# A change to a kernel

A Trainium2 kernel in raw Bass. Each change is traced through the code before it is run; then its result is given, and at the end why.

## The inputs

From the reference program:

~~~python
kernel_name = 'mk_prb_d1_jaxref_r4_a33c2a'
~~~

The reference program's inputs, by name, type and shape:

~~~text
L0_attn_x: float32 [4, 2048, 256]
L0_attn_wq1: float32 [128, 128]
L0_attn_bq1: float32 [128]
L0_attn_wk1: float32 [128, 128]
L0_attn_bk1: float32 [128]
L0_attn_wv1: float32 [128, 128]
L0_attn_bv1: float32 [128]
L0_attn_wo1: float32 [128, 128]
L0_attn_bo1: float32 [128]
L0_attn_wq2: float32 [128, 128]
L0_attn_bq2: float32 [128]
L0_attn_wk2: float32 [128, 128]
L0_attn_bk2: float32 [128]
L0_attn_wv2: float32 [128, 128]
L0_attn_bv2: float32 [128]
L0_attn_wo2: float32 [128, 128]
L0_attn_bo2: float32 [128]
L0_attn_g1: float32 [128]
L0_attn_be1: float32 [128]
L0_attn_g2: float32 [128]
L0_attn_be2: float32 [128]
L0_attn_w_ff1: float32 [1024, 256]
L0_attn_b_ff1: float32 [1024]
L0_attn_w_ff2: float32 [256, 1024]
L0_attn_b_ff2: float32 [256]
L0_attn_g_ff: float32 [256]
L0_attn_be_ff: float32 [256]
L0_ffn_W1: float32 [256, 1024]
L0_ffn_b1: float32 [1024]
L0_ffn_W2: float32 [1024, 256]
L0_ffn_b2: float32 [256]
~~~

## The kernel

This version passes the check below. Parts that the changes do not touch are left out, as marked.

~~~python
import numpy as np
import concourse.bass as bass
from concourse import mybir
from contextlib import ExitStack, contextmanager
B, S, D = 4, 2048, 256
DH = D // 2
HEADS, DK = 8, 16
FF = 1024
EPS = 1e-5
ALPHA, BETA = 0.1, 0.1
P = 128
TILES = S // P
CHUNK = 512
CHUNKS = S // CHUNK
CT = CHUNK // P
GROUPS = 2
GH = HEADS // GROUPS
ROW = P // GH
HB = FF // P
SLOT = 1024
SUM_LIMIT = 1e30
GROW = 64.0
K_PART = [0, 0, 1]
# ... lines 24 to 27 left out
PAIRS = HEADS // 2
# ... lines 29 to 40 left out
SAMPLE = 16
MAX_TILES = SLOT // (HEADS * SAMPLE)
MAX_USES = {"sample": TILES * HEADS * SAMPLE // SLOT, "all": HEADS * TILES * 2}
# ... lines 44 to 50 left out
HALF_TOK = HT * P
HALVES = TILES // HT
X_GROW, Y_GROW, W_GROW = 8.0, 4.0, 64.0
# ... lines 54 to 61 left out
class Semaphores:
    def __init__(self, new):
# ... lines 64 to 66 left out
        self.work_made = new("work_made")
        self.work_read = new("work_read")
# ... lines 69 to 73 left out
        self.k_out = new("k_out")
# ... lines 75 to 95 left out
        self.yt_made = new("yt_made")
        self.yt_saved = new("yt_saved")
        self.ff_read = new("ff_read")
        self.back_in = new("back_in")
        self.o_ready = new("o_ready")
        self.stored = new("stored")
        self.step = new("dve_steps")
class Steps:
    def __init__(self, eng, sem):
        self.eng, self.sem, self.base, self.n = eng, sem, 0, 0
# ... lines 106 to 108 left out
    def settle(self, wait=None):
        (wait or self.eng.wait_ge)(*(() if wait is None else (self.eng,)), self.sem, self.base + self.n)
    @contextmanager
    def over(self, times, per):
        base, n = self.base, self.n
        with self.eng.Fori(0, times) as i:
            self.base = base + i * per
            yield i
# ... lines 117 to 123 stand in the diff
        for a in range(2):
            k = self.take(2)
            if a == 1:
                self.branch[0]["turn"] = self.take(1)
# ... lines 128 to 134 stand in the diff
        self.n += k
        return self.n - k
def build(nc, x, packed, w_ff, w_ffn, out):
# ... lines 138 to 141 left out
    with ctx:
# ... lines 143 to 158 left out
        wo = c("wo").rearrange("p (a g n) -> p a g n", a=2, g=GROUPS)
        ident = c("ident")
# ... lines 161 to 167 left out
        slot = [ctx.enter_context(nc.psum_tensor(f"slot{i}", [P, SLOT], f32)) for i in range(4)]
        def sem(name):
            return ctx.enter_context(nc.semaphore(name))
# ... lines 171 to 175 left out
        def hold(eng, semaphore, value):
            eng.wait_ge(semaphore, value)
            eng.sem_inc(held, 1)
# ... lines 179 to 187 left out
        def fast_programs():
# ... lines 189 to 193 left out
            k_st = sb("k_st", [P, PAIRS, S], f16)
            q_st = sb("q_st", [P, PAIRS, S], f16)
            wf_parts = sb("wf_parts", [P, 2, 4 * SLOT], f16)
            w_parts = sb("w_parts", [P, 2, 4 * SLOT], f16)
            att = sb("att", [P, 2, CHUNK])
# ... lines 199 to 206 left out
            negmax = sb("negmax", [P, HEADS, TILES])
# ... lines 208 to 219 left out
            w1_hi, w1_lo = (w_parts[:, i, 0:2 * FF].rearrange("p (k n) -> p k n", k=2) for i in range(2))
            w2_hi, w2_lo = (w_parts[:, i, 2 * FF:4 * FF].rearrange("p (m n) -> p m n", m=HB) for i in range(2))
# ... lines 222 to 228 stand in the diff
            yt_parts = area[:, 0:SLOT].bitcast(f16).rearrange("p (i n) -> p i n", i=2)
            yt_hi, yt_lo = yt_parts[:, 0], yt_parts[:, 1]
# ... lines 231 to 234 left out
            k_parts = p_half[:, 0:PARTS * S].rearrange("p (i s) -> p i s", i=PARTS)
# ... lines 236 to 242 stand in the diff
            work_made = sem("work_made")
            work_read = sem("work_read")
# ... lines 245 to 249 left out
            k_out = sem("k_out")
# ... lines 251 to 254 left out
            stack_in = [sem(f"stack_in_{g}") for g in range(GROUPS)]
            k_first_in = [sem(f"k_first_in_{g}") for g in range(GROUPS)]
# ... lines 257 to 272 left out
            wf_split = sem("wf_split")
            raw_in = sem("raw_in")
            w_split = sem("w_split")
# ... lines 276 to 284 left out
            yt_made = sem("yt_made")
            yt_rounded = sem("yt_rounded")
            yt_saved = sem("yt_saved")
            ff_read = sem("ff_read")
            back_in = sem("back_in")
            o_ready = sem("o_ready")
# ... lines 291 to 296 left out
            def fill(eng, a, g, stack, parts, which, landed):
                pairs = slice(GH // 2 * g, GH // 2 * (g + 1))
                for half in range(2):
                    for r, part in enumerate(parts):
                        src = part_dram[a, which, part, DK * GH * g:DK * GH * (g + 1), :]\
                            .rearrange("(n h d) s -> h d n s", h=2, d=DK)[half]
                        at = HALF * half + DK * r
                        eng.dma_start(stack[at:at + DK, pairs, :], src).then_inc(landed[g], 16)
                    if which:
                        at = HALF * half + STACK
                        eng.dma_start(stack[at:at + 2, pairs, :], m_dram[a, :, GH * g + half:GH * (g + 1):2, :])\
                            .then_inc(landed[g], 16)
            def sync_program(sp):
# ... lines 310 to 312 left out
                def prologue(b):
                    for a in range(2):
                        br = 2 * b + a
# ... lines 316 to 327 stand in the diff
                    sp.dma_start(second[:, i % 2], src).then_inc(second_in[i % 2], 16)
# ... lines 329 to 358 left out
                sp.sem_inc(stored, 16)
                sp.sem_inc(second_out, 32)
                load_x(0)
                sp.dma_start(con[:, :], packed).then_inc(consts_in, 16)
                sp.dma_start(w_raw, w_ffn).then_inc(raw_in, 16)
                sp.dma_start(wf_raw, w_ff).then_inc(wf_in, 16)
                sp.wait_ge(ones_made, 1)
                for pair in range(PAIRS):
                    for half in range(2):
                        at = HALF * half + STACK
                        sp.dma_start(k_st[at:at + 2, pair, :], k_ones).then_inc(ones_out, 16)
# ... lines 370 to 372 left out
            def pool_program(pool):
                def spilled(br):
                    hold(pool, k_out, 16 * (br + 1) + 16)
                    hold(pool, q_out, 16 * (br + 1) + 16)
# ... lines 377 to 389 stand in the diff
                    for g in range(GROUPS):
                        hold(pool, pv_done, TILES * (UNITS2 * b + CHUNKS * (g + 1)) + 2)
                        fill(pool, 1, g, k_st, K_PART, 0, stack_in)
                        fill(pool, 1, g, q_st, Q_PART, 1, stack_in)
                def first_y(b, cc):
                    n = CHUNKS * b + cc
                    y4 = resid[:, CT * cc:CT * (cc + 1), :]
                    pool.wait_ge(y_normal, n + 1)
                    pool.tensor_tensor(y4, y4, rows("gamma", CT), ALU.mult).then_inc(y_scaled, 1)
                    pool.wait_ge(y_scaled, n + 1)
                    pool.tensor_tensor(y4, y4, rows("beta", CT), ALU.add).then_inc(y_ready, 1)
                def nets(b):
                    for cc in range(CHUNKS):
                        for m in range(HB):
# ... lines 404 to 426 stand in the diff
                pool.memset(k_ones, GROW * GROW).then_inc(ones_made, 1)
# ... lines 428 to 430 left out
                pool.tensor_scalar(b1_grown[:, :], c("b1"), X_GROW * W_GROW, None, ALU.mult).then_inc(bias_grown, 1)
                pool.tensor_scalar(bf_grown[:, :], c("b_ff1"), Y_GROW * W_GROW, None, ALU.mult).then_inc(bias_grown, 1)
# ... lines 433 to 439 stand in the diff
                    for j in range(4):
                        k, tok = j // 2, slice((j % 2) * SLOT, (j % 2 + 1) * SLOT)
                        if k == 0:
                            copy(j, xt[0][:, tok])
                        act.wait_ge(work_made, b * order.uses + j + 1)
                        act.activation(xt_hi[:, k, tok], slot[j][:, :], ACT.Identity, scale=X_GROW).then_inc(act_saved, 1)
                    for a in range(2):
                        br = 2 * b + a
                        at = order.branch[a]
                        for which, (parts, first) in enumerate(((k_parts, at["k"]), (q_parts, at["q"]))):
# ... lines 450 to 452 left out
                            act.wait_ge(q_out if which else k_out, 16 * (br + 1))
                            for i in range(2):
                                act.wait_ge(work_made, b * order.uses + first + i + 1)
                                act.activation(parts[:, 0, i * SLOT:(i + 1) * SLOT], slot[(first + i) % 4][:, :], ACT.Identity,
                                               bias=bqk[:, 2 * a + which:2 * a + which + 1]).then_inc(first_part, 1)
# ... lines 458 to 463 stand in the diff
                                     lambda flat: flat.rearrange("p (t n) -> p t n", t=8)).then_inc(act_saved, 1)
                def first(b):
                    act.wait_ge(raw_in, 16)
# ... lines 467 to 472 stand in the diff
                def attention(b):
                    for n in range(UNITS2 * STEPS):
                        act.wait_ge(scores_made, UNITS2 * STEPS * b + n + 1)
# ... lines 476 to 486 stand in the diff
                        for m in range(HB):
                            bank = slot[m // 2 % 2][:, (m % 2) * CHUNK:(m % 2 + 1) * CHUNK]
                            act.wait_ge(hid_made, HB * n + m + 1)
                            act.wait_ge(hid_ready, HB * n + m + 1)
# ... lines 491 to 507 stand in the diff
                act.sem_inc(q_out, 16)
                act.wait_ge(consts_in, 16)
                batches(act, first, middle, last)
            def vector_program(dve):
# ... lines 512 to 573 left out
                def add_projection(b, n):
# ... lines 575 to 582 left out
                    dve.tensor_tensor(part, side.rearrange("p (t n) -> p t n", t=CT), part, ALU.add).then_inc(out_read, 1)
                def hidden_half(b, i, k):
                    n = HB * (HALVES * b + i) + k
                    bank = side[:, (k % 2) * HALF_TOK:(k % 2 + 1) * HALF_TOK]
                    dve.wait_ge(hid2_made, n + 1)
                    dve.tensor_scalar(hid_one[:, :], bank, b1_grown[:, k:k + 1], 0.0, ALU.add, ALU.max).then_inc(hid2_read, 1)
# ... lines 589 to 591 left out
                    dve.tensor_tensor(hid_lo[:, k, :], hid_one[:, :], hid_hi[:, k, :], ALU.subtract).then_inc(hid2_ready, 1)
# ... lines 593 to 602 left out
                def first_y(b, cc):
                    n = CHUNKS * b + cc
# ... lines 605 to 614 stand in the diff
                    dve.wait_ge(stored, 16 * (n + 1))
                    dve.wait_ge(net_done, n + 2)
# ... lines 617 to 623 stand in the diff
                    step(dve.tensor_tensor(o4, o4, rows("gamma_ff", CT), ALU.mult))
                    step.settle()
                    dve.wait_ge(back_in, 16 * (n + 1))
                    dve.tensor_tensor(o4, o4, x4, ALU.add).then_inc(o_ready, 1)
                    dve.wait_ge(o_ready, n + 2)
                def prologue(b, before=None):
                    w0 = b * order.uses
                    def made(j):
                        dve.wait_ge(work_made, w0 + j + 1)
                    def pass_on(use):
                        dve.wait_ge(act_saved, ACT_USES * b + use + 1)
                        dve.sem_inc(work_read, 1)
                    def low_part(j):
                        k, tok = j // 2, slice((j % 2) * SLOT, (j % 2 + 1) * SLOT)
                        dve.wait_ge(act_saved, ACT_USES * b + j + 1)
                        dve.scalar_tensor_tensor(xt_lo[:, k, tok], slot[j][:, :], X_GROW, xt_hi[:, k, tok], ALU.mult, ALU.subtract)\
                            .then_inc(work_read, 1)
                    def turn(a):
                        place = order.branch[a]["turn"]
                        made(place)
                        src = slot[place % 4][:, 0:P]
                        if a == 1 or not isinstance(b, int):
                            dve.wait_ge(m_out, 16 * (2 * b + a))
                        step(dve.tensor_scalar(negmax_t[:, 0, :], src, GROW ** -2, None, ALU.mult))
                        step.settle()
                        dve.scalar_tensor_tensor(negmax_t[:, 1, :], src, GROW ** -2, negmax_t[:, 0, :], ALU.mult, ALU.subtract)\
                            .then_inc(negmax_parts, 1)
                        dve.wait_ge(negmax_parts, 2 * b + a + 1)
                        dve.sem_inc(work_read, 1)
# ... lines 653 to 664 left out
                    for a in range(2):
                        br = 2 * b + a
# ... lines 667 to 670 left out
                        def split(which, parts, first, halves=range(2)):
                            for i in halves:
                                lo, hi = i * SLOT, (i + 1) * SLOT
                                dve.wait_ge(first_part, 4 * br + 2 * which + i + 1)
                                dve.scalar_tensor_tensor(parts[:, 1, lo:hi], slot[(first + i) % 4][:, :], bqk[:, 2 * a + which:2 * a + which + 1],
                                                         parts[:, 0, lo:hi], ALU.add, ALU.subtract).then_inc(parts_ready, 1)
                                dve.wait_ge(parts_ready, 4 * br + 2 * which + i + 1)
                                dve.sem_inc(work_read, 1)
# ... lines 679 to 684 left out
                        dve.tensor_tensor(k_diag[:, :, :], k_parts[:, 0:1, 0:S:S // SAMPLE].broadcast_to([P, HEADS, SAMPLE]),
                                          c("own").rearrange("p (h n) -> p h n", n=1).broadcast_to([P, HEADS, SAMPLE]),
                                          ALU.mult).then_inc(diag_ready, 1)
# ... lines 688 to 693 stand in the diff
                                pass_on(ACT_HOLT + i)
                        split(1, q_parts, at["q"])
                        for i in range(2):
                            pass_on(ACT_VALUES[a] + i)
# ... lines 698 to 703 stand in the diff
                                              slot[(at["max"] + i) % 4][:, :].rearrange("p (t h k) -> p t h k", h=HEADS, k=SAMPLE),
                                              AX.X, ALU.max, negate=True).then_inc(work_read, 1)
# ... lines 706 to 718 left out
                def attention(b, next_norm):
                    for n in range(UNITS2):
# ... lines 721 to 742 left out
                        else:
# ... lines 744 to 757 left out
                            if not next_norm and n in NORM_UNITS:
                                i_ = NORM_UNITS.index(n)
                                lo = i_ % 2 * 2 * FF
                                weights_fine(((4 + i_, (w_parts, wf_parts)[i_ // 2][:, 0, lo:lo + 2 * FF],
                                               (W1_LIMIT, W2_LIMIT, WF1_LIMIT, W2_LIMIT)[i_]),))
                            if n in Y_UNITS:
# ... lines 764 to 775 stand in the diff
                    prologue(b + 1, b)
                    nets(b)
                def last(b):
# ... lines 779 to 781 left out
                    invert(0)
# ... lines 783 to 794 stand in the diff
                dve.wait_ge(consts_in, 16)
                dve.tensor_scalar(c("wqk"), c("wqk"), GROW, None, ALU.mult).then_inc(grown, 1)
                dve.tensor_scalar(c("bqk"), c("bqk"), GROW, None, ALU.mult).then_inc(grown, 1)
                dve.wait_ge(grown, 2)
# ... lines 799 to 807 stand in the diff
                last(B - 1)
# ... lines 809 to 812 left out
                dve.tensor_reduce(least[:, :], slot[0][0:1, 0:P], AX.X, ALU.min).then_inc(added, 1)
# ... lines 814 to 819 stand in the diff
                    pe.wait_ge(att_ready, u + 1)
                    if n == UNITS2 - 1:
                        pe.wait_ge(net2_read, HT * HALVES * (b + 1))
                    elif n % 2:
                        pe.wait_ge(hid2_read, HB * (HALVES * b + i) + 4)
# ... lines 825 to 831 stand in the diff
                    if k == 4 and i > 0:
                        pe.wait_ge(out_read, UNITS2 * b + 2 * i)
                    elif k > 0:
                        pe.wait_ge(hid2_read, HB * h + k)
                    elif i > 0:
                        pe.wait_ge(net2_read, HT * h)
                    bank = side[:, (k % 2) * HALF_TOK:(k % 2 + 1) * HALF_TOK]
# ... lines 839 to 845 stand in the diff
                    t, first = k // 4, 2 * (k % 4)
                    if k == 0:
                        pe.wait_ge(hid2_read, HB * (h + 1))
                    if k == 4:
                        pe.wait_ge(out_read, UNITS2 * b + 2 * i + 1)
                    for m in (first, first + 1):
# ... lines 852 to 861 stand in the diff
                        pe.wait_ge(work_read, w0 + j + 1)
                    def transpose8(j, src):
# ... lines 864 to 874 stand in the diff
                        if j == 3 and before is not None:
                            out_projection(before, UNITS2 - 1)
                            pe.wait_ge(out_read, UNITS2 * b)
                        transpose8(j, lambda t: xn[:, 8 * (j % 2) + t, (j // 2) * DH:(j // 2 + 1) * DH])
                    for a in range(2):
                        br = 2 * b + a
                        at = order.branch[a]
                        def project(which, first):
                            for i in range(2):
# ... lines 884 to 887 left out
                                mm.then_inc(work_made, 1)
# ... lines 889 to 895 stand in the diff
                                bank = slot[j % 4][:, (k % 2) * CHUNK:(k % 2 + 1) * CHUNK]
                                if k == 0:
                                    free(at["state"])
# ... lines 899 to 901 left out
                                if k == 1:
                                    pe.sem_inc(work_made, 1)
# ... lines 904 to 913 left out
                                if k % 2:
                                    mm.then_inc(work_made, 1)
                        project(1, at["q"])
                        for i in range(2):
                            free(at["v"] + i)
                            for t in range(8):
# ... lines 920 to 930 stand in the diff
                            free(at["max"] + i)
                            for t in range(MAX_TILES):
                                tok = slice((MAX_TILES * i + t) * P, (MAX_TILES * i + t + 1) * P)
                                cols = slice(t * HEADS * SAMPLE, (t + 1) * HEADS * SAMPLE)
# ... lines 935 to 943 stand in the diff
                        if kt == 0 and c_ == 0:
                            hold(pe, stack_in[g], 16 * ((K_LOADS + 2 * Q_LOADS) * b + (Q_LOADS, K_LOADS + 2 * Q_LOADS)[a]))
                            if a == 0:
                                hold(pe, k_first_in[g], 16 * K_LOADS * (b + 1))
# ... lines 948 to 953 stand in the diff
                                               q_st[rows_, pair, c_ * CHUNK:(c_ + 1) * CHUNK], start=True, stop=True)
                            mm.then_inc(scores_made, 1)
                    scores(0, 0)
                    for unit, (a, g, c_) in enumerate(UNIT_LIST):
                        u = UNITS2 * b + unit
                        net_kts = FIRST_NET_KTS if unit == 0 else NET_KTS
                        for kt in range(TILES):
# ... lines 961 to 964 left out
                            if kt in net_kts:
                                (second_out_part if unit % 2 else second_hidden)(b, unit // 2, net_kts.index(kt))
                            if kt == PROJECTION_KT and unit > 0:
# ... lines 968 to 973 stand in the diff
                                mm = pe.matmul(o_bank[ROW * j:ROW * j + DK + 1, :], v_sb[:, a, kt, GH * g + j, :],
# ... lines 975 to 999 stand in the diff
                                    mm = pe.matmul(slot[m // 2 % 2][:, (m % 2) * CHUNK:(m % 2 + 1) * CHUNK], w[:, k, m * P:(m + 1) * P],
                                                   src[:, k * CHUNK:(k + 1) * CHUNK], start=(r + k == 0), stop=(r == 2 and k == 1))
# ... lines 1002 to 1008 stand in the diff
                                for r, (src, w) in enumerate(((h_hi, wf2_hi), (h_hi, wf2_lo), (h_lo, wf2_hi))):
                                    mm = pe.matmul(bank[:, t * D:(t + 1) * D], src[:, m, t * P:(t + 1) * P], w[:, m, :],
                                                   start=(m == 0 and r == 0), stop=(m == HB - 1 and r == 2))
                        mm.then_inc(net_done, 1)
# ... lines 1013 to 1028 stand in the diff
                pe.wait_ge(consts_in, 16)
                batches(pe, first, middle, last)
                pe.wait_ge(added, 2)
                pe.transpose(slot[0][0:1, 0:P], all_fine[:, :], ident).then_inc(checked, 1)
            return sync_program, pool_program, scalar_program, vector_program, tensor_program
        def general_programs():
# ... lines 1035 to 1043 left out
            att = xt
# ... lines 1045 to 1048 left out
            k_st = nc.alloc_sbuf_tensor_at("k_st_all", [P, PAIRS, S], f32r, offset=stacks_at)
            q_st = nc.alloc_sbuf_tensor_at("q_st_all", [P, PAIRS, S], f32r, offset=stacks_at + PAIRS * S * 4)
            scratch = over("scratch_all", [P, SLOT])
            negmax = over("negmax_all", [P, HEADS, TILES])
# ... lines 1053 to 1062 left out
            def raw(ap):
# ... lines 1064 to 1066 left out
            nets = stacks[:, 0].rearrange("p h s -> p (h s)")
# ... lines 1068 to 1084 left out
            order = Order(MAX_USES["all"])
# ... lines 1086 to 1095 left out
            def sync_program(sp):
# ... lines 1097 to 1101 left out
                def prologue(b):
                    for a in range(2):
                        br = 2 * b + a
                        for which, (parts, out) in enumerate(((k_parts, s.k_out), (q_parts, s.q_out))):
                            hold(sp, s.parts_ready, 4 * br + 2 * which + 2)
                            sp.dma_start(part_dram[a, which].rearrange("i p s -> p i s"), raw(parts)).then_inc(out, 16)
                        hold(sp, s.negmax_parts, br + 1)
                        sp.dma_start(m_dram[a].rearrange("i h (t n) -> (h t) i n", t=TILES), raw(negmax_t)).then_inc(s.m_out, 16)
# ... lines 1110 to 1142 left out
            def pool_program(pool):
# ... lines 1144 to 1150 left out
                def fill(a, g, stack, parts, which):
                    pairs = slice(GH // 2 * g, GH // 2 * (g + 1))
                    for half in range(2):
                        for r, part in enumerate(parts):
                            src = part_dram[a, which, part, DK * GH * g:DK * GH * (g + 1), :]\
                                .rearrange("(n h d) s -> h d n s", h=2, d=DK)[half]
                            at = HALF * half + DK * r
                            pool.dma_start(raw(stack[at:at + DK, pairs, :]), src).then_inc(s.stack_in[g], 16)
                        at = HALF * half + STACK
                        src = m_dram[a, :, GH * g + half:GH * (g + 1):2, :] if which else ones_dram[:, 0:GH // 2, :]
                        pool.dma_start(raw(stack[at:at + 2, pairs, :]), src).then_inc(s.stack_in[g], 16)
# ... lines 1162 to 1170 left out
                def prologue(b):
                    first_q(b)
                    fill_k(0, 0)
                    for cc in range(CHUNKS):
                        second_net(b, cc)
                    fill_k(0, 1)
                    fill_q(0, 1)
                    residual(b)
# ... lines 1179 to 1313 left out
                    def turn(a):
                        place = order.branch[a]["turn"]
                        made(place)
                        src = slot[place % 4][:, 0:P]
                        if a == 1 or not isinstance(b, int):
                            dve.wait_ge(s.m_out, 16 * (2 * b + a))
                        step(dve.tensor_scalar(negmax_t[:, 0, :], src, GROW ** -2, None, ALU.mult))
                        step.settle()
                        dve.scalar_tensor_tensor(negmax_t[:, 1, :], src, GROW ** -2, raw(negmax_t[:, 0, :]), ALU.mult, ALU.subtract)\
                            .then_inc(s.negmax_parts, 1)
                        dve.wait_ge(s.negmax_parts, 2 * b + a + 1)
                        dve.sem_inc(s.work_read, 1)
# ... lines 1326 to 1414 left out
                def first_y(b, cc, y4=y4):
                    n = CHUNKS * b + cc
                    srcs = [resid[:, ds(cc * CT + t, 1), a * DH:(a + 1) * DH].rearrange("p t n -> p (t n)")
                            for t in range(CT) for a in range(2)]
                    normalise(srcs, [y4[:, t, a * DH:(a + 1) * DH] for t in range(CT) for a in range(2)])
                    step(dve.tensor_tensor(y4, y4, rows("gamma", CT), ALU.mult))
                    step.settle()
                    dve.tensor_tensor(y4, y4, rows("beta", CT), ALU.add).then_inc(s.y_ready, 1)
                    dve.wait_ge(s.y_ready, n + 2)
# ... lines 1424 to 1481 left out
                    def free(j):
                        pe.wait_ge(s.work_read, w0 + j + 1)
# ... lines 1484 to 1487 left out
                    def turn(a):
                        at = order.branch[a]
                        pe.wait_ge(s.work_read, w0 + at["max"] + MAX_USES["all"] + 4)
                        free(at["turn"])
                        pe.transpose(slot[at["turn"] % 4][:, 0:P], negmax[:, :, :].rearrange("p h t -> p (h t)"), ident).then_inc(s.work_made, 1)
# ... lines 1493 to 1589 left out
                def transpose_y(n, y, bank, read):
                    pe.wait_ge(s.y_ready, n + 2)
                    pe.wait_ge(s.ff_read, read)
                    for k in range(2):
                        for t in range(CT):
                            mm = pe.transpose(bank[:, k * CHUNK + t * P:k * CHUNK + (t + 1) * P], y[:, t, k * P:(k + 1) * P], ident)
                    mm.then_inc(s.yt_made, 1)
# ... lines 1597 to 1732 left out
    wo = np.zeros((GH, ROW, 2, GROUPS, DH), np.float32)
# ... lines 1734 to 1766 left out
~~~

## The check

Each version is built for the chip and then run in the instruction-level simulator with its race detector on. The run must end, and the outputs must be finite and agree with the reference within bounds. A version can fail by a data race, a semaphore race, a deadlock, NaN or inf, wrong values, a read of memory that it has not written, or a refusal by the build. The simulator fills memory that was never written with NaN and refuses most reads of bytes that still belong to an earlier tile.

## Change 1, to the kernel above

~~~diff
--- before.py
+++ after.py
@@ -117,7 +117,7 @@
             assert self.n == n + per, (self.n - n, per)
         self.base, self.n = base, n + times * per
 class Order:
-    def __init__(self, max_uses):
+    def __init__(self, max_uses, y=False):
         self.n = 0
         self.turn = self.take(4)
         self.branch = []
@@ -128,7 +128,7 @@
             state = self.take(1) if a == 0 else None
             holt = self.take(2) if a == 0 else None
             self.branch.append(dict(k=k, state=state, holt=holt, q=self.take(2), v=self.take(2),
-                                    back=self.take(2) if a == 0 else None,
+                                    back=self.take(2) if a == 0 else None, y=self.take(1) if a and y else None,
                                     max=self.take(max_uses), turn=self.take(1) if a else None))
         self.uses = self.n
     def take(self, k):
@@ -222,7 +222,7 @@
             wf1_hi, wf1_lo = (wf_parts[:, i, 0:2 * FF].rearrange("p (k n) -> p k n", k=2) for i in range(2))
             wf2_hi, wf2_lo = (wf_parts[:, i, 2 * FF:4 * FF].rearrange("p (m n) -> p m n", m=HB) for i in range(2))
             wf_raw = resid[:, :, :].rearrange("p t n -> p (t n)")
-            w_raw = q_st[:, :, :].rearrange("p h s -> p (h s)").bitcast(f32)
+            w_raw = wf_parts[:, :, :].rearrange("p i n -> p (i n)").bitcast(f32)
             hid_flat = hid_parts[:, :, :, :].rearrange("p i m n -> p (i m n)")
             k_ones = hid_flat[0:2, 0:S]
             xt = area[:, 0:S], area[:, S:2 * S]
@@ -236,7 +236,7 @@
             q_parts = p_half[:, PARTS * S:2 * PARTS * S].rearrange("p (i s) -> p i s", i=PARTS)
             h_hi, h_lo = (p_half[:, i * HB * CHUNK:(i + 1) * HB * CHUNK].rearrange("p (m n) -> p m n", m=HB) for i in range(2))
             o_bank, side = slot[3][:, 0:CHUNK], slot[3][:, CHUNK:]
-            order = Order(MAX_USES["sample"])
+            order = Order(MAX_USES["sample"], True)
             x_in = [sem(f"x_in_{cc}") for cc in range(CHUNKS)]
             xn_ready = sem("xn_ready")
             xn_used = sem("xn_used")
@@ -316,12 +316,12 @@
                         for which, (parts, out_sem) in enumerate(((k_parts, k_out), (q_parts, q_out))):
                             hold(sp, parts_ready, 4 * br + 2 * which + 2)
                             sp.dma_start(part_dram[a, which].rearrange("i p s -> p i s"), parts).then_inc(out_sem, 16)
+                        if a == 1:
+                            hold(sp, k_out, 16 * br + 16)
+                            for g in range(GROUPS):
+                                fill(sp, 0, g, k_st, K_PART, 0, k_first_in)
                         hold(sp, negmax_parts, br + 1)
                         sp.dma_start(m_dram[a].rearrange("i h (t n) -> (h t) i n", t=TILES), negmax_t[:, :, :]).then_inc(m_out, 16)
-                        if a == 0:
-                            hold(sp, k_out, 16 * (br + 1) + 16)
-                            for g in range(GROUPS):
-                                fill(sp, 0, g, k_st, K_PART, 0, k_first_in)
                 def load_half(b, i):
                     hold(sp, second_out, 16 * (HALVES * b + max(i, 1) + 1))
                     src = x_v[ds(b, 1), :, HT * i:HT * (i + 1), :].rearrange("b p t d -> p (b t) d")
@@ -377,13 +377,11 @@
                     hold(pool, m_out, 16 * (br + 1))
                 def prologue(b):
                     spilled(2 * b)
-                    if isinstance(b, int):
-                        pool.wait_ge(w_split, 2)
                     for g in range(GROUPS):
                         fill(pool, 0, g, q_st, Q_PART, 1, stack_in)
                 def residual(b):
                     hold(pool, work_read, b * order.uses + order.branch[0]["back"] + 2 + 4)
-                    pool.wait_ge(ff_read, CHUNKS * b + 1)
+                    pool.wait_ge(ff_read, CHUNKS * b + 2)
                     pool.tensor_tensor(resid[:, :, :], xn[:, :, :], rows("bo", TILES), ALU.add).then_inc(xn_used, 1)
                 def refill(b):
                     spilled(2 * b + 1)
@@ -404,23 +402,23 @@
                             n = HB * (CHUNKS * b + cc) + m
                             pool.wait_ge(hid_read, n + 1 + 4)
                             pool.tensor_tensor(h_lo[:, m, :], h_one[:, m % 2, :], h_hi[:, m, :], ALU.subtract).then_inc(hid_ready, 1)
-                        if cc + 2 < CHUNKS:
-                            first_y(b, cc + 2)
+                        if cc == 0:
+                            first_y(b, CHUNKS - 1)
                 def first(b):
                     prologue(b)
                     pool.wait_ge(wf_split, 2)
                     residual(b)
                 def middle(b):
                     refill(b)
-                    first_y(b, 0)
-                    first_y(b, 1)
+                    for cc in range(CHUNKS - 1):
+                        first_y(b, cc)
                     prologue(b + 1)
                     nets(b)
                     residual(b + 1)
                 def last(b):
                     refill(b)
-                    first_y(b, 0)
-                    first_y(b, 1)
+                    for cc in range(CHUNKS - 1):
+                        first_y(b, cc)
                     nets(b)
                 pool.sem_inc(y_ready, 1)
                 pool.sem_inc(hid_ready, 2)
@@ -433,7 +431,7 @@
                 pool.wait_ge(ones_out, 16 * HEADS)
                 batches(pool, first, middle, last)
             def scalar_program(act):
-                def prologue(b):
+                def prologue(b, before=None):
                     def copy(use, dst, form=lambda flat: flat):
                         act.wait_ge(work_made, b * order.uses + use + 1)
                         return act.activation(dst, form(slot[use % 4][:, :]), ACT.Identity)
@@ -458,6 +456,9 @@
                         for i in range(2):
                             copy(at["v"] + i, v_sb[:, a, 8 * i:8 * (i + 1), :, 0:DK],
                                  lambda flat: flat.rearrange("p (t h n) -> p t h n", t=8, n=DK)).then_inc(act_saved, 1)
+                        if a == 1 and before is not None:
+                            act.wait_ge(work_made, b * order.uses + at["y"] + 1)
+                            act.activation(yt_hi, slot[at["y"] % 4][:, :], ACT.Identity, scale=Y_GROW).then_inc(yt_rounded, 1)
                         if a == 0:
                             for i in range(2):
                                 copy(at["back"] + i, xn[:, 8 * i:8 * (i + 1), DH:D],
@@ -467,6 +468,7 @@
                     act.activation(w_parts[:, 0], w_raw, ACT.Identity, scale=W_GROW).then_inc(w_split, 1)
                     prologue(b)
                     act.wait_ge(wf_in, 16)
+                    act.wait_ge(w_split, 2)
                     act.activation(wf_parts[:, 0], wf_raw, ACT.Identity, scale=W_GROW).then_inc(wf_split, 1)
                     hold(act, k_out, 16 * 2 * (b + 1) + 16)
                     hold(act, q_out, 16 * 2 * (b + 1) + 16)
@@ -476,11 +478,10 @@
                         if n % 2 == 0:
                             act.wait_ge(pv_done, UNITS2 * TILES * b + n // 2 + 1)
                         act.activation(p_sb[:, n % 4, :], slot[n % 3][:, :], ACT.Exp, scale=0.25 / GROW ** 2).then_inc(exp_done, 1)
-                def round_y(b, cc):
-                    act.wait_ge(yt_made, CHUNKS * b + cc + 1)
+                def round_y(b, cc, ahead):
+                    act.wait_ge(yt_made, (CHUNKS - 1) * b + cc + ahead)
                     act.activation(yt_hi, slot[2 + cc % 2][:, :], ACT.Identity, scale=Y_GROW).then_inc(yt_rounded, 1)
-                def nets(b):
-                    round_y(b, 0)
+                def nets(b, ahead=0):
                     for cc in range(CHUNKS):
                         n = CHUNKS * b + cc
                         act.wait_ge(net_done, n + 1)
@@ -491,17 +492,19 @@
                             act.activation(h_one[:, m % 2, :], bank, ACT.Relu, bias=bf_grown[:, m:m + 1])
                             act.activation(h_hi[:, m, :], bank, ACT.Relu, bias=bf_grown[:, m:m + 1]).then_inc(hid_read, 1)
                         if cc + 1 < CHUNKS:
-                            round_y(b, cc + 1)
+                            round_y(b, cc + 1, ahead)
                 def middle(b):
                     attention(b)
                     act.wait_ge(stored, 16 * (CHUNKS * b + 1))
-                    prologue(b + 1)
+                    prologue(b + 1, b)
                     hold(act, k_out, 16 * 2 * (b + 2) + 16)
                     hold(act, q_out, 16 * 2 * (b + 2) + 16)
                     nets(b)
                 def last(b):
                     attention(b)
-                    nets(b)
+                    act.wait_ge(yt_made, (CHUNKS - 1) * b + 1)
+                    act.activation(yt_hi, slot[2][:, :], ACT.Identity, scale=Y_GROW).then_inc(yt_rounded, 1)
+                    nets(b, 1)
                 act.sem_inc(exp_done, 3)
                 act.sem_inc(hid_read, 4)
                 act.sem_inc(k_out, 16)
@@ -605,10 +608,10 @@
                     dve.wait_ge(out_read, UNITS2 * b + UNITS2 - CHUNKS + cc + 1)
                     normalise([resid[:, CT * cc + t, a * DH:(a + 1) * DH] for t in range(CT) for a in range(2)])
                     dve.sem_inc(y_normal, 1)
-                def low_y(b, cc):
+                def low_y(b, cc, bank):
                     n = CHUNKS * b + cc
                     dve.wait_ge(yt_rounded, n + 1)
-                    dve.scalar_tensor_tensor(yt_lo, slot[2 + cc % 2][:, :], Y_GROW, yt_hi, ALU.mult, ALU.subtract).then_inc(yt_saved, 1)
+                    dve.scalar_tensor_tensor(yt_lo, bank[:, :], Y_GROW, yt_hi, ALU.mult, ALU.subtract).then_inc(yt_saved, 1)
                 def finish(b, cc):
                     n = CHUNKS * b + cc
                     y4 = resid[:, CT * cc:CT * (cc + 1), :]
@@ -617,7 +620,7 @@
                     dve.wait_ge(y_ready, n + 2)
                     dve.scalar_tensor_tensor(o4, slot[2 + cc % 2][:, :].rearrange("p (t n) -> p t n", t=CT), 1.0 / (Y_GROW * W_GROW * W_GROW), y4,
                                              ALU.mult, ALU.add).then_inc(ff_read, 1)
-                    dve.wait_ge(ff_read, n + 2)
+                    dve.wait_ge(ff_read, n + 3)
                     step(dve.tensor_tensor(o4, o4, rows("b_ff2", CT), ALU.add))
                     step.settle()
                     normalise([o4[:, t, :] for t in range(CT)])
@@ -688,6 +691,11 @@
                         if at["holt"] is not None:
                             for k in range(2, CHUNKS):
                                 save_state(k)
+                            if before is not None:
+                                first_y(before, 2)
+                            else:
+                                dve.wait_ge(w_split, 1)
+                                dve.scalar_tensor_tensor(w_parts[:, 1], w_raw, W_GROW, w_parts[:, 0], ALU.mult, ALU.subtract).then_inc(w_split, 1)
                             dve.wait_ge(state_saved, CHUNKS * (b + 1))
                             dve.sem_inc(work_read, 1)
                             for i in range(2):
@@ -698,6 +706,11 @@
                         if a == 0:
                             for i in range(2):
                                 pass_on(ACT_BACK + i)
+                        else:
+                            if before is not None:
+                                low_y(before, 0, slot[at["y"] % 4])
+                                dve.wait_ge(yt_saved, CHUNKS * before + 1)
+                            dve.sem_inc(work_read, 1)
                         for i in range(MAX_USES["sample"]):
                             made(at["max"] + i)
                             dve.tensor_reduce(negmax[:, :, MAX_TILES * i:MAX_TILES * (i + 1)].rearrange("p h t -> p t h"),
@@ -764,12 +777,10 @@
                                 first_y(b, Y_UNITS.index(n))
                             second_tile(b, i, 1)
                 def nets(b):
-                    low_y(b, 0)
+                    first_y(b, CHUNKS - 1)
                     for cc in range(CHUNKS):
-                        if cc + 2 < CHUNKS:
-                            first_y(b, cc + 2)
                         if cc + 1 < CHUNKS:
-                            low_y(b, cc + 1)
+                            low_y(b, cc + 1, slot[2 + (cc + 1) % 2])
                         finish(b, cc)
                 def middle(b):
                     attention(b, True)
@@ -783,12 +794,14 @@
                     invert(1)
                     attended(b, UNITS2 - 1)
                     add_projection(b, UNITS2 - 1)
+                    low_y(b, 0, slot[2])
+                    first_y(b, 2)
                     nets(b)
                     check_sums(b, UNITS2 - 1)
                 dve.sem_inc(work_read, 4)
                 dve.sem_inc(o_read, 1)
-                for semaphore in (ff_read, o_ready):
-                    dve.sem_inc(semaphore, 1)
+                dve.sem_inc(ff_read, 2)
+                dve.sem_inc(o_ready, 1)
                 for q in range(CHUNKS):
                     layer_norm(0, q)
                 first_state(0)
@@ -799,9 +812,8 @@
                 dve.tensor_tensor(c("b2"), c("b2"), c("beta_ff"), ALU.add).then_inc(added, 1)
                 dve.wait_ge(added, 1)
                 prologue(0)
-                for raw, parts, done in ((w_raw, w_parts, w_split), (wf_raw, wf_parts, wf_split)):
-                    dve.wait_ge(done, 1)
-                    dve.scalar_tensor_tensor(parts[:, 1], raw, W_GROW, parts[:, 0], ALU.mult, ALU.subtract).then_inc(done, 1)
+                dve.wait_ge(wf_split, 1)
+                dve.scalar_tensor_tensor(wf_parts[:, 1], wf_raw, W_GROW, wf_parts[:, 0], ALU.mult, ALU.subtract).then_inc(wf_split, 1)
                 dve.wait_ge(bias_grown, 2)
                 with step.over(B - 1, PER_MIDDLE) as b:
                     middle(b)
@@ -814,6 +826,11 @@
                 dve.wait_ge(added, 3)
                 dve.tensor_scalar(again[:, :], least[:, :], 0.5, None, ALU.is_lt).then_inc(flagged, 1)
             def tensor_program(pe):
+                def narrow(out, lhs, rhs, start, stop):
+                    for r in range(P // ROW):
+                        mm = pe.matmul(out[ROW * r:ROW * (r + 1), :], lhs[:, ROW * r:ROW * (r + 1)], rhs, start=start, stop=stop,
+                                       skip_group_check=True)
+                    return mm
                 def out_projection(b, n):
                     a, g, c_ = UNIT_LIST[n]
                     u, i = UNITS2 * b + n, (n + 1) // 2
@@ -825,7 +842,7 @@
                     else:
                         pe.wait_ge(net2_read, HT * (HALVES * b + i) + 1)
                     for t in range(CT):
-                        mm = pe.matmul(side[:, t * P:(t + 1) * P], att[:, n % 2, t * P:(t + 1) * P], wo[:, a, g, :], start=True, stop=True)
+                        mm = narrow(side[:, t * P:(t + 1) * P], att[:, n % 2, t * P:(t + 1) * P], wo[:, a, g, :], True, True)
                     mm.then_inc(out_made, 1)
                 def second_hidden(b, i, k):
                     h = HALVES * b + i
@@ -839,7 +856,7 @@
                     tok = slice(HALF_TOK * i, HALF_TOK * (i + 1))
                     for n, (w, src) in enumerate(((w1_hi, xt_hi), (w1_hi, xt_lo), (w1_lo, xt_hi))):
                         for f in range(2):
-                            mm = pe.matmul(bank, w[:, f, k * P:(k + 1) * P], src[:, f, tok], start=(n + f == 0), stop=(n == 2 and f == 1))
+                            mm = narrow(bank, w[:, f, k * P:(k + 1) * P], src[:, f, tok], n + f == 0, n == 2 and f == 1)
                     mm.then_inc(hid2_made, 1)
                 def second_out_part(b, i, k):
                     h = HALVES * b + i
@@ -852,10 +869,15 @@
                         if t == 0:
                             pe.wait_ge(hid2_ready, HB * h + m + 1)
                         for n, (src, w) in enumerate(((hid_hi, w2_hi), (hid_hi, w2_lo), (hid_lo, w2_hi))):
-                            mm = pe.matmul(side[:, t * D:(t + 1) * D], src[:, m, t * P:(t + 1) * P], w[:, m, :],
-                                           start=(m == 0 and n == 0), stop=(m == HB - 1 and n == 2))
+                            mm = narrow(side[:, t * D:(t + 1) * D], src[:, m, t * P:(t + 1) * P], w[:, m, :],
+                                        m == 0 and n == 0, m == HB - 1 and n == 2)
                     if first == HB - 2:
                         mm.then_inc(net2_made, 1)
+                def turn(b, a):
+                    at, w0 = order.branch[a], b * order.uses
+                    pe.wait_ge(work_read, w0 + at["max"] + MAX_USES["sample"] + 4)
+                    pe.wait_ge(work_read, w0 + at["turn"] + 1)
+                    pe.transpose(slot[at["turn"] % 4][:, 0:P], negmax[:, :, :].rearrange("p h t -> p (h t)"), ident).then_inc(work_made, 1)
                 def prologue(b, before=None):
                     w0 = b * order.uses
                     def free(j):
@@ -864,11 +886,6 @@
                         for t in range(8):
                             mm = pe.transpose(slot[j % 4][:, t * P:(t + 1) * P], src(t), ident)
                         mm.then_inc(work_made, 1)
-                    def turn(a):
-                        at = order.branch[a]
-                        pe.wait_ge(work_read, w0 + at["max"] + MAX_USES["sample"] + 4)
-                        free(at["turn"])
-                        pe.transpose(slot[at["turn"] % 4][:, 0:P], negmax[:, :, :].rearrange("p h t -> p (h t)"), ident).then_inc(work_made, 1)
                     pe.wait_ge(work_read, w0 + 4)
                     for j in range(4):
                         pe.wait_ge(normed, CHUNKS * b + 2 * (j % 2) + 2)
@@ -889,7 +906,7 @@
                         pe.wait_ge(work_read, w0 + (2 if a == 0 else order.branch[0]["holt"] + 2) + 4)
                         project(0, at["k"])
                         if a == 1:
-                            turn(0)
+                            turn(b, 0)
                         if at["holt"] is not None:
                             for k in range(CHUNKS):
                                 j = at["holt"] + k // 2
@@ -920,11 +937,15 @@
                                 tok = 8 * i + t
                                 mm = pe.matmul(slot[(at["v"] + i) % 4][:, t * P:(t + 1) * P], xt[a][:, tok * P:(tok + 1) * P], wv[:, a, :],
                                                start=True, stop=True)
-                            mm.then_inc(work_made, 1)
+                            without_y = a == 1 and i == 1 and before is None
+                            mm.then_inc(work_made, 2 if without_y else 1)
                         if a == 0:
                             for i in range(2):
                                 free(at["back"] + i)
                                 transpose8(at["back"] + i, lambda t: xt[1][:, (8 * i + t) * P:(8 * i + t + 1) * P])
+                        elif before is not None:
+                            free(at["y"])
+                            transpose_y(before, 0, slot[at["y"] % 4]).then_inc(work_made, 1)
                         pe.wait_ge(first_part, 4 * (br + 1))
                         pe.wait_ge(diag_ready, br + 1)
                         for i in range(MAX_USES["sample"]):
@@ -935,9 +956,6 @@
                                 mm = pe.matmul(slot[(at["max"] + i) % 4][:, cols], q_parts[:, 0, tok],
                                                k_diag[:, :, :].rearrange("p h k -> p (h k)"), start=True, stop=True)
                             mm.then_inc(work_made, 1)
-                        if a == 1:
-                            turn(1)
-                    pe.wait_ge(work_read, (b + 1) * order.uses + 4)
                 def attention(b):
                     def scores(unit, kt):
                         a, g, c_ = UNIT_LIST[unit]
@@ -948,6 +966,8 @@
                         for n in (2 * kt, 2 * kt + 1):
                             at = STEPS * unit + n
                             pe.wait_ge(exp_done, UNITS2 * STEPS * b + at - 2 + 3)
+                            if at == 2:
+                                pe.wait_ge(ff_read, CHUNKS * b + 1)
                             for k in range(2):
                                 pair, rows_ = GH // 2 * g + n % 2, slice(HALF * k, HALF * k + ROWS)
                                 mm = pe.matmul(slot[at % 3][:, k * CHUNK:(k + 1) * CHUNK], k_st[rows_, pair, kt * P:(kt + 1) * P],
@@ -968,6 +988,8 @@
                                 out_projection(b, unit - 1)
                             if kt == 0:
                                 pe.wait_ge(o_read, u + 1)
+                                if unit == 0:
+                                    pe.wait_ge(ff_read, CHUNKS * b + 2)
                             pe.wait_ge(exp_done, STEPS * u + 2 * kt + 2 + 3)
                             for j in range(GH):
                                 n = 2 * kt + j // 2
@@ -975,25 +997,27 @@
                                                p_sb[:, n % 4, (j % 2) * CHUNK:(j % 2 + 1) * CHUNK],
                                                start=(kt == 0), stop=(kt == TILES - 1), skip_group_check=True)
                             mm.then_inc(pv_done, 1)
-                def transpose_y(b, cc):
+                def transpose_y(b, cc, bank):
                     n = CHUNKS * b + cc
-                    bank = slot[2 + cc % 2]
                     pe.wait_ge(y_ready, n + 2)
                     if cc >= 2:
-                        pe.wait_ge(ff_read, n)
-                    pe.wait_ge(wf_split, 2)
+                        pe.wait_ge(ff_read, n + 1)
                     for k in range(2):
                         for t in range(CT):
                             mm = pe.transpose(bank[:, k * CHUNK + t * P:k * CHUNK + (t + 1) * P],
                                               resid[:, CT * cc + t, k * P:(k + 1) * P], ident)
-                    mm.then_inc(yt_made, 1)
-                def nets(b):
-                    transpose_y(b, 0)
+                    return mm
+                def nets(b, following=None):
+                    at = order.branch[1]
                     for cc in range(CHUNKS):
                         n = CHUNKS * b + cc
                         bank = slot[2 + cc % 2]
                         pe.wait_ge(yt_saved, n + 1)
                         for m in range(HB):
+                            if following is not None and cc == 0 and m == 2:
+                                pe.wait_ge(work_read, following * order.uses + at["max"] + 1 + 4)
+                            if following is not None and cc == 0 and m == 4:
+                                turn(following, 1)
                             pe.wait_ge(hid_read, HB * n + m + 1)
                             for r, (w, src) in enumerate(((wf1_hi, yt_hi), (wf1_hi, yt_lo), (wf1_lo, yt_hi))):
                                 for k in range(2):
@@ -1002,7 +1026,9 @@
                             mm.then_inc(hid_made, 1)
                         for t in range(CT):
                             if t == CT - 1 and cc + 1 < CHUNKS:
-                                transpose_y(b, cc + 1)
+                                if following is not None and cc == 0:
+                                    pe.wait_ge(work_read, (following + 1) * order.uses + 4)
+                                transpose_y(b, cc + 1, slot[2 + (cc + 1) % 2]).then_inc(yt_made, 1)
                             for m in range(HB):
                                 if t == 0:
                                     pe.wait_ge(hid_ready, HB * n + m + 1 + 2)
@@ -1013,16 +1039,19 @@
                 def first(b):
                     pe.wait_ge(v_ones_made, 2)
                     prologue(b)
+                    turn(b, 1)
+                    pe.wait_ge(work_read, (b + 1) * order.uses + 4)
                     pe.wait_ge(w_split, 2)
                 def middle(b):
                     attention(b)
+                    pe.wait_ge(wf_split, 2)
                     prologue(b + 1, b)
-                    nets(b)
-                    pe.wait_ge(ff_read, CHUNKS * (b + 1) + 1)
+                    nets(b, b + 1)
                 def last(b):
                     attention(b)
                     out_projection(b, UNITS2 - 1)
                     pe.wait_ge(out_read, UNITS2 * (b + 1))
+                    transpose_y(b, 0, slot[2]).then_inc(yt_made, 1)
                     nets(b)
                 pe.sem_inc(pv_done, 2)
                 pe.sem_inc(net_done, 1)
~~~

### Trace

**Step 1. The hunks.**
- `Order`: one optional use `y` in branch 1.
- `w_raw` moves from `q_st` to `wf_parts`.
- The fast order asks for `y`.
- Sync: the k fill of branch 0 moves behind the branch-1 spills.
- Pool: the `w_split` wait goes, `ff_read` thresholds shift, and `first_y` 0..2 come early with 3 after chunk 0.
- Act: `yt_hi` of chunk 0 is made inside `prologue`, `yt_made` is recounted, and there is a `w_split` wait before `wf_parts[:, 0]`.
- DVE: `low_y` takes a bank, `first_y(before, 2)` and the `w` low part sit in `prologue`, `work_read` gains one increment, and `ff_read` starts at 2.
- PE: `narrow`, a shared `turn`, y transposed in `prologue`, `turn(following, 1)` in `nets`, and `ff_read` waits inside `attention`.

**Step 2. Use numbers.** `MAX_USES["sample"]` is 16·8·16/1024 = 2. Initial uses are 0..3. Branch 0 has k 4,5; state 6; holt 7,8; q 9,10; v 11,12; back 13,14; max 15,16. Branch 1 has k 17,18; the branch-0 turn 19; q 20,21; v 22,23; y 24; max 25,26; turn 27. So `uses` = 28, y is in slot 0, max in slots 1 and 2, and turn in slot 3. The general order keeps `y=False` and is unaltered.

**Step 3. Does batch 0 keep the counts?** PE has no y there, so the second v use does `mm.then_inc(work_made, 2 if without_y else 1)`, and `work_made` goes 23 to 25. Act waits for 24 for that copy, which 25 meets. DVE's `else` branch does `dve.sem_inc(work_read, 1)` in both cases. PE's `free(25)` needs 26 = 4 + uses 0..21, and slot 1 was last used by 21. The counts agree.

**Step 4. `w_raw`.** `wf_parts` holds 2·4096 f16, which is 4096 f32 per partition, the same as the old view. Who overwrites it? Act writes `wf_parts[:, 0]` only after `act.wait_ge(w_split, 2)`; increment 1 is act's own read of `w_raw` and 2 is DVE's. DVE writes `wf_parts[:, 1]` after `wf_split` ≥ 1, which is behind that. DVE's read waits for `w_split` ≥ 1, and act makes that before its prologue, so no cycle forms. Pool's dropped wait guarded `q_st`, which no longer holds raw weights.

**Step 5. Sync's k fill.** Can `hold(sp, k_out, 16 * br + 16)` pass on a mixture of two spills, since the branch-1 k DMA is issued before it? With batch 0, br = 1 and the value is 32: the initial 16 plus the branch-0 spill. Act writes `k_parts` for br = 1 only after `act.wait_ge(... k_out, 16 * (br + 1))` = 32, and sync issues the second spill only after `parts_ready`, which follows that write. The first spill has therefore fully landed before the second is issued. The skill page on DMA warns that two DMAs in flight sharing a semaphore can blur the count; here they are never in flight together.

**Step 6. y chunk 0 in the prologue.** PE's `free(24)` wants w0+25, so uses through 20 are read and slot 0 is clear. `y_ready` ≥ 4b+2 comes from pool's `first_y(b, 0)`, ahead of pool's `prologue(b + 1)`. Act waits for `work_made` 25 and writes `yt_hi` over the first columns of `xt[0]`. The last readers of `xt[0]` printed are branch-0 PE matmuls, and PE completes matmuls in program order, so 25 covers them. DVE's `low_y(before, 0, slot[0])` waits for `yt_rounded` 4b+1, and `yt_saved` is then waited before `work_read` rises.

**Step 7. `nets(b, b + 1)`.** Hidden m = 0,1 write slot 0 after `yt_saved`. m = 2 writes slot 1 after `work_read` ≥ w0+30, so use 25 is read. At m = 4 `turn` waits for w0+31, so both max uses are read; it writes slot 3. The chunk-0 output then goes to slot 2, free since use 26 was read. Before the chunk-1 transpose into slot 3, PE waits for w0+32, the turn's read.
Does this hang? DVE in `turn(1)` needs use 27, which needs hidden m = 0..3. Act has held only for the k and q spills, which sync issues before holding for the second `negmax_parts`. Pool needs the branch-0 `k_out`, `q_out` and `m_out` and y 0..2; y 2 comes from `first_y(before, 2)` in branch 0 of DVE's prologue. No cycle appears.

**Step 8. h buffers over the parts.** `h_hi` lies over `k_parts` and `h_lo` over `q_parts`, while the max matmuls read `q_parts`. Act writes `h_hi` after `hid_made`, which PE issues behind the max matmuls, and pool writes `h_lo` after act's `hid_read`; DVE's diagonal read precedes the max matmuls by `diag_ready`. Closed.

**Step 9. `yt_made` and `ff_read`.** Middles add three `yt_made`, and `round_y` waits for 3b+cc. The last batch waits for 3b+1, then 3b+cc+1. `ff_read` starts at 2: `finish` waits n+3, `transpose_y` for chunk 2 waits 4b+3 = finish of chunk 0, and chunk 3 waits 4b+4. `residual(b + 1)` waits 4(b+1)+2, all four finishes. Y chunk 3 is normalised at the start of DVE `nets` and scaled by pool after chunk 0, before PE needs it at the end of chunk 2.

**Step 10. The next attention.** The wait at the end of `middle` is gone. Scores 0 and 1 use slots 0 and 1; act's hidden reads are covered through `hid_ready`, which PE waited on for every m. Score 2 uses slot 2 and waits for 4b+1, the finish of chunk 2. `o_bank` waits for 4b+2 before its first write. For `side`, `second_hidden(b, 0, 0)` has no wait of its own and runs before that `ff_read` line if kt 0 belongs to `FIRST_NET_KTS`. That constant is left out. If it starts later than 0, the wait precedes it. The printed lines show no failure.

**Step 11. `narrow`.** ROW = 32, giving four column slices into partitions 0, 32, 64 and 96. The skill page on PSUM says `first_mm` clears bits per bank and quadrant, so each slice starts and accumulates alone. The second t of `side` starts after the first t's group has ended. PE completes in order, so the increment on the last slice covers all four. `pv` already writes at these start partitions.

**Step 12. Steps and names.** DVE's middle still has four `first_y` (two in attention, one in prologue, one in nets), so `PER_MIDDLE` holds. `transpose_y` is bound before `prologue` is called. The number of `hold` calls is unchanged.

**Step 13. Last batch.** PE waits for `out_read` 16(b+1), transposes chunk 0 into slot 2, and act rounds it. DVE does `low_y`, `first_y(b, 2)` and nets. The chain runs without a cycle.

**Step 14. Weighing.** No fault follows from the printed lines. The riskiest new access is the early start of attention while DVE still reads slots 2 and 3; `pe.wait_ge(ff_read, CHUNKS * b + 1)` and `+ 2` close it, apart from the unseen first kt of the side network. The forecast is a pass.

Verdict before the run: it passes the check (chance of passing: 76 in 100).

### Result

The version passed the check. It also gave the right result on a Trainium2 chip.

## Why change 1 passed

A near version failed with a semaphore race:

~~~text
SemaphoreRace: PE (I-19183) increments semaphore 111:work_made from 24 to 25 and is not ordered after Activation (I-1432)'s wait for it >= 21, which can be met by PE (I-19161) (incremented it to 21) and also by this update: on hardware the wait may pass after either.
~~~

From that version to this one:

~~~diff
--- before.py
+++ after.py
@@ -938,5 +938,6 @@
                                 mm = pe.matmul(slot[(at["v"] + i) % 4][:, t * P:(t + 1) * P], xt[a][:, tok * P:(tok + 1) * P], wv[:, a, :],
                                                start=True, stop=True)
-                            mm.then_inc(work_made, 1)
+                            without_y = a == 1 and i == 1 and before is None
+                            mm.then_inc(work_made, 2 if without_y else 1)
                         if a == 0:
                             for i in range(2):
@@ -946,6 +947,4 @@
                             free(at["y"])
                             transpose_y(before, 0, slot[at["y"] % 4]).then_inc(work_made, 1)
-                        else:
-                            pe.sem_inc(work_made, 1)
                         pe.wait_ge(first_part, 4 * (br + 1))
                         pe.wait_ge(diag_ready, br + 1)
~~~

The change adds use 24 to branch 1, which batch 0 must count without doing. The near version counted it with a bare `pe.sem_inc(work_made, 1)` behind the v matmuls. PE's last wait before it is the `free` of use 23: `work_read` at 24, which is 4 plus uses 0 to 19. Nothing there shows that Activation has passed its wait for use 20, at 21.

The message names that pair: the increment from 24 to 25 against Activation's wait for `>= 21`. The skill page on PSUM gives the rule: a sequencer instruction waits only for earlier engine instructions to be dispatched, so its increment can fire while matmuls are in flight. The bare increment may land early and stand in for the one that use 20's matmul owes. Activation could then read the bank too soon.

Here `mm.then_inc(work_made, 2 if without_y else 1)` puts both counts on use 23's last matmul. Engine-attached increments fire on completion and matmuls complete in program order, so 25 comes only after uses 20 to 22 have counted. Activation's wait for 24 is met by 25, and DVE still adds its one `work_read`. The older `pe.sem_inc(work_made, 1)` under `if k == 1` stands in the passing kernel; what protects it is in left-out lines. The near version on a chip: not run.

The trace in hindsight. The forecast was right. Step 3 decided the count: `work_made` goes from 23 to 25, the wait for 24 is met, and `free(25)` needs 26. It never asked why the two increments ride on the matmul rather than on a separate instruction, which is the near version's fault; Steps 6 and 11 used in-order completion only for the reads of `xt[0]` and for `narrow`. Step 10 rested on the left-out `FIRST_NET_KTS`, and Step 12's count for `PER_MIDDLE` on left-out definitions. The pass shows no failure from either in the simulator, and the chip gave the right result.

To carry over. When a path skips a PE use but must still count it, check that the substitute increment is attached to a matmul, or is otherwise ordered after each earlier wait on that semaphore or after the increments which that wait counted. A bare `sem_inc` on PE can overtake matmuls in flight and meet an earlier wait on the same semaphore.
